# A change to a kernel

A Trainium2 kernel in raw Bass. Each change is traced through the code before it is run; then its result is given, and at the end why.

## The inputs

From the reference program:

~~~python
kernel_name = 'mk_adaln_d2_jaxref_r8_1b7aad'
~~~

The reference program's inputs, by name, type and shape:

~~~text
L0_attn_x: float32 [2, 1024, 128]
L0_attn_Wq: float32 [128, 128]
L0_attn_Wk: float32 [128, 128]
L0_attn_Wv: float32 [128, 128]
L0_ffn_cn_w1: float32 [128, 128]
L0_ffn_cn_b1: float32 [128]
L0_ffn_cn_w2: float32 [128, 64]
L0_ffn_cn_b2: float32 [64]
L0_ffn_cn_w3: float32 [64, 32]
L0_ffn_cn_b3: float32 [32]
L0_ffn_cn_w4: float32 [32, 1]
L0_ffn_cn_b4: float32 [1]
L0_ffn_gc_w1: float32 [128, 64]
L0_ffn_gc_b1: float32 [64]
L0_ffn_gc_w2: float32 [64, 32]
L0_ffn_gc_b2: float32 [32]
L0_ffn_gc_w3: float32 [32, 1]
L0_ffn_gc_b3: float32 [1]
L0_ffn_adaptive_range: float32 [1]
L0_c: float32 [2, 128]
L0_wmod: float32 [128, 768]
L1_attn_norm_w: float32 [2, 128]
L1_attn_in_proj_w: float32 [2, 512, 128]
L1_attn_conv_w: float32 [2, 256, 4]
L1_attn_conv_b: float32 [2, 256]
L1_attn_x_proj_w: float32 [2, 40, 256]
L1_attn_dt_w: float32 [2, 256, 8]
L1_attn_dt_b: float32 [2, 256]
L1_attn_A_log: float32 [2, 256, 16]
L1_attn_Dp: float32 [2, 256]
L1_attn_out_w: float32 [2, 128, 256]
L1_ffn_ln_gamma: float32 [128]
L1_ffn_ln_beta: float32 [128]
L1_ffn_router_w: float32 [128, 8]
L1_ffn_gate_up_w: float32 [8, 128, 1024]
L1_ffn_down_w: float32 [8, 512, 128]
L1_ffn_shared_gate_up_w: float32 [128, 256]
L1_ffn_shared_down_w: float32 [128, 128]
L1_c: float32 [2, 128]
L1_wmod: float32 [128, 768]
~~~

## The kernel

This version passes the check below. Parts that the changes do not touch are left out, as marked.

~~~python
from contextlib import ExitStack
from itertools import count
import numpy as np
import concourse.bass as bass
from concourse import mybir
F32 = mybir.dt.float32
BF16 = mybir.dt.bfloat16
U32 = mybir.dt.uint32
ALU = mybir.AluOpType
ACT = mybir.ActivationFunctionType
AX_X = mybir.AxisListType.X
P = 128
NB = 2
S = 1024
D = 128
TOK = NB * S
NT = TOK // P
TB = S // P
CH = 512
NC = TOK // CH
H, HD = 16, 8
BH = NB * H
DI, DS, DTR, KW = 256, 16, 8, 4
NBLK = DI // P
NL = 2
E, FF = 8, 512
FB = FF // P
EPS = 1e-5
BETA = 0.6
CPL_COLS = ("cn_b1", "cn_b2", "cn_b3", "cn_w4", "cn_b4", "gc_b1", "gc_b2", "gc_w3", "gc_b3", "adaptive_range")
_keys = count()
class Track:
    def __init__(self, ctx, nc, engine, name):
        self.engine = engine
        self.sem = ctx.enter_context(nc.semaphore(f"done_{name}"))
        self.n = 0
        self.key = next(_keys)
        self.seen = {}
    def __call__(self, instruction):
        instruction.then_inc(self.sem, 1)
        self.n += 1
        return (self.sem, self.n, self.key)
    def need(self, *marks):
        for mark in marks:
            if mark is None:
                continue
            sem, n, key = mark
            if self.seen.get(key, 0) < n:
                self.engine.wait_ge(sem, n)
                self.seen[key] = n
    def last(self):
        return (self.sem, self.n, self.key) if self.n else None
class Arrival:
    def __init__(self, ctx, nc, name):
        self.sem = ctx.enter_context(nc.semaphore(name))
        self.n = 0
        self.key = next(_keys)
    def __call__(self, instruction):
        instruction.then_inc(self.sem, 16)
        self.n += 16
    def mark(self):
        return (self.sem, self.n, self.key)
class Event:
    def __init__(self, ctx, nc, name, engine, before=0, credit=32):
        self.sem = ctx.enter_context(nc.semaphore(name))
        self.credit = credit
        engine.sem_inc(self.sem, credit - before)
    def __call__(self, instruction, by=1):
        instruction.then_inc(self.sem, by)
        return instruction
    def wait(self, engine, count):
        engine.wait_ge(self.sem, count + self.credit)
class Banks:
    def __init__(self, tensors):
        self.tensors = tensors
        self.free = [()] * len(tensors)
        self.at = 0
    def take(self, writer):
        k = self.at % len(self.tensors)
        self.at += 1
        writer.need(*self.free[k])
        return k, self.tensors[k]
    def release(self, k, *marks):
        self.free[k] = marks
def build(nc, A, out):
    ctx = ExitStack()
    with ctx:
        V = Track(ctx, nc, nc.vector, "vector")
        S_ = Track(ctx, nc, nc.scalar, "scalar")
        G = Track(ctx, nc, nc.gpsimd, "gpsimd")
        T = Track(ctx, nc, nc.tensor, "tensor")
        Q = Track(ctx, nc, nc.sync, "sync")
        K = Kernel(nc, ctx, A, out, V, S_, G, T, Q)
# ... lines 94 to 99 left out
class Kernel:
    def __init__(self, nc, ctx, A, out, V, S_, G, T, Q):
        self.nc, self.ctx, self.A, self.out = nc, ctx, A, out
        self.V, self.S, self.G, self.T, self.Q = V, S_, G, T, Q
        self.tracks = (V, S_, G, T)
        self.serial = 0
    def sb(self, scope, name, shape, dt=F32):
        return scope.enter_context(self.nc.sbuf_tensor(name, shape, dt))
    def banks(self, scope, name, n, dt=F32):
        return Banks([scope.enter_context(self.nc.psum_tensor(f"{name}{k}", [P, CH], dt)) for k in range(n)])
    def settle(self):
        for t in self.tracks + (self.Q,):
            t.need(*[o.last() for o in self.tracks])
    def constants(self):
        nc, A, ctx = self.nc, self.A, self.ctx
# ... lines 115 to 193 left out
    def rstd(self, ts, src, scale, *marks):
        nc, G = self.nc, self.G
        G.need(self.m_half, *marks)
        a = G(nc.gpsimd.tensor_scalar(self.ve[:, ts], src, scale, EPS, ALU.mult, ALU.add))
        G.need(a)
        return G(nc.gpsimd.tensor_tensor(self.rs[:, ts], self.ve[:, ts], self.half[:, ts], ALU.pow))
# ... lines 200 to 218 left out
    def parts(self):
        cuts = (0, TB, 3 * TB // 2, NT)
        return [(t, e, slice(at, to), at // TB) for t, e, at, to in
                zip((self.V, self.V, self.G), (self.nc.vector, self.nc.vector, self.nc.gpsimd), cuts, cuts[1:])]
    def add_gated(self, src, l, i, marks):
        done = []
        for eng, e, ts, b in self.parts():
            n = ts.stop - ts.start
            eng.need(*marks[ts])
            row = self.mrow[l][:, b, i:i + 1, :].to_broadcast([P, n, D])
            m = eng(e.tensor_tensor(src[:, ts, :], src[:, ts, :], row, ALU.mult))
            eng.need(m)
            done += [eng(e.tensor_tensor(self.X[:, ts, :], self.X[:, ts, :], src[:, ts, :], ALU.add))] * n
        return done
# ... lines 233 to 256 left out
    def attention(self):
        nc, A, V, S_, G, T, Q = self.nc, self.A, self.V, self.S, self.G, self.T, self.Q
        with ExitStack() as scope:
            sb = lambda n, s, d=F32: self.sb(scope, n, s, d)
            parts = nc.dram_tensor("qk_parts", (2, 3, BH, HD, S), BF16, kind="Internal").ap()
# ... lines 262 to 269 left out
            NS = 4
# ... lines 271 to 281 left out
            KR, KM = 96, 99
# ... lines 283 to 297 left out
            ring_mm = ev("ring_mm", nc.tensor, 33)
# ... lines 299 to 305 left out
            ND = 12
            ORDER = ("EBEBBQBEBEBOBQTBEBEBDBQBEBEBBQB", "EBEBBQBEBEBBQTBEBEBBQBEBEBOBQDB")
            SC = float(HD) ** -0.5
            def load(h, s):
                s2_mm.wait(nc.sync, 8 * (h - 3))
                for i in range(3):
                    loaded[s](nc.sync.dma_start(kp[s][24 * i:24 * i + 24, :],
                                                parts[1][:, bass.ds(h, 1)].rearrange("p a d t -> (p a) d t")), 16)
                    for j in range(3):
                        loaded[s](nc.sync.dma_start(qp[s][24 * i + 8 * j:24 * i + 8 * j + 8, :],
                                                    parts[0][i, bass.ds(h, 1)].rearrange("a d t -> (a d) t")), 16)
            normed = self.layer_norm(self.X, (self.in_x.mark(),) * NT)
            with ExitStack() as pre:
                ring = self.banks(pre, "pre_ps", 8)
                self.mod_cols(0, ring)
                rows = [self.mod_rows_of(0, ring)]
                ht = self.turn(ring, normed, lambda b: self.mcol[0][:, 1, b:b + 1],
                               lambda b: self.mcol[0][:, 0, b:b + 1], (self.m_col,))
                p = [self.sb(pre, f"part{i}", [P, 2, TOK], BF16) for i in range(3)]
                rest = self.sb(pre, "part_rest", [P, 2, TOK])
# ... lines 326 to 328 left out
                for c in range(NC):
                    cs = slice(c * CH, (c + 1) * CH)
                    T.need(ht[c])
                    for side in range(2):
                        k, ps = ring.take(T)
                        mm = T(nc.tensor.matmul(ps[:], w[:, side, :], self.HT[:, cs], start=True, stop=True))
                        S_.need(mm)
                        a = S_(nc.scalar.activation(p[0][:, side, cs], ps[:], ACT.Copy))
# ... lines 337 to 345 left out
                    if c % 2:
                        b = c // 2
                        for side in range(2):
                            Q.need(*wrote[side, c], *wrote[side, c - 1])
                            for i in range(3):
                                to_dram[b](nc.sync.dma_start(
                                    parts[side, i, b * H:(b + 1) * H].rearrange("h d t -> (h d) t"),
                                    p[i][:, side, b * S:(b + 1) * S]))
                    k, ps = ring.take(T)
                    for j in range(4):
                        tile = 4 * c + j
                        mm = nc.tensor.matmul(ps[:, j * P:(j + 1) * P], self.HT[:, tile * P:(tile + 1) * P],
                                              w[:, 2, :], start=True, stop=True)
                    mm = T(mm)
                    S_.need(mm)
# ... lines 361 to 374 left out
            sc1 = scope.enter_context(nc.psum_tensor("score_q", [P, 2, CH], F32))
            sc2 = scope.enter_context(nc.psum_tensor("score_k", [P, 2, 2, CH], F32))
            avp = scope.enter_context(nc.psum_tensor("av_ps", [P, 2, CH], F32))
            class Ring:
                PAIR = 2 * (2 * TB + 1)
                base, p = -33, 0
                def step(self):
                    g, bank = self.base + self.p, (self.p + self.odd) % 2
                    self.p += 1
                    ring_read.wait(nc.tensor, g - 1)
                    return g, bank
                def enter(self, base, odd):
                    self.base, self.p, self.odd = base, 0, odd
                def here(self):
                    return self.base + self.p
            ring = Ring()
            def max_score(h, s, turn, j):
                if j == 0:
                    loaded[s].wait(nc.tensor, 16 * ND * (turn + 1))
                    split.wait(nc.vector, 5 * (h - 1))
                qt, kh = j // 2, j % 2
                g, bank = ring.step()
                ring_mm(nc.tensor.matmul(sc1[:, bank, :], qp[s][0:KR, qt * P:(qt + 1) * P],
                                         kp[s][0:KR, kh * CH:(kh + 1) * CH], start=True, stop=True))
                ring_mm.wait(nc.vector, g + 1)
                ring_read(nc.vector.tensor_reduce(mx[s % 2][:, qt, kh:kh + 1], sc1[:, bank, :], AX_X, ALU.max))
            def max_part(h, s, k, start):
                z, o, e = mx[s % 2], ms[s % 2], nc.gpsimd
                if k:
                    split.wait(e, 5 * h + k)
                    if k == 1:
                        ring_mm.wait(e, start)
                else:
                    ring_read.wait(nc.vector, start)
                split((lambda: nc.vector.tensor_reduce(nm[:], z[:], AX_X, ALU.max, negate=True),
                       lambda: e.tensor_copy(o[:, 0, :], nm[:]),
                       lambda: e.tensor_tensor(nr[:], nm[:], o[:, 0, :], ALU.subtract),
                       lambda: e.tensor_copy(o[:, 1, :], nr[:]),
                       lambda: e.tensor_tensor(o[:, 2, :], nr[:], o[:, 1, :], ALU.subtract))[k]())
            def max_turn(h, s, turn):
                split.wait(nc.tensor, 5 * h + 5)
                g, bank = ring.step()
                mtp = sc1[:, bank, 0:64].bitcast(BF16)
                ring_mm(nc.tensor.transpose(mtp[0:3 * TB, :], ms[s % 2][:].rearrange("p a k -> p (a k)"),
                                            self.identb[:]))
                ring_mm.wait(nc.vector, g + 1)
                max_in[(s - 2) % NS].wait(nc.vector, 48 * ((turn if s >= 2 else turn - 1) + 1))
                ring_read(nc.vector.tensor_copy(mt[s % 2][:], mtp[0:3 * TB, :]))
                ring_read.wait(nc.sync, g + 1)
                for i in range(3):
                    max_in[s](nc.sync.dma_start(
                        qp[s][96 + i:97 + i, :].rearrange("a (k q) -> a k q", k=TB),
                        mt[s % 2][TB * i:TB * i + TB, :]), 16)
            def put_v(h, s):
                av_mm.wait(nc.gpsimd, 4 * (h - 1))
                v_put(nc.gpsimd.tensor_copy(va[s % 2][:, :, 16 * (s % 2):16 * (s % 2) + HD],
                                            vt[:, bass.ds(h, 1), :, :].rearrange("p a k d -> p (a k) d")))
            def exp_pair(h, s, turn, r):
# ... lines 433 to 436 left out
                for j in range(2):
                    mm = nc.tensor.matmul(sc2[:, r % 2, j, :], kp[s][0:KM, (kt + j) * P:(kt + j + 1) * P],
                                          qp[s][0:KM, qh * CH:(qh + 1) * CH], start=True, stop=True)
                s2_mm(mm)
                if r % 2 == 0:
# ... lines 442 to 445 left out
            def av_quad(h, s, u, pair):
                if u == 0:
                    v_put.wait(nc.tensor, h + 1)
                if s % 2 == 0 and u % 2 == 0:
                    divided.wait(nc.tensor, 2 * pair - 1 + u // 2)
                exped.wait(nc.tensor, 8 * h + 2 * u + 2)
                for j in range(4):
                    mm = nc.tensor.matmul(avp[32 * j:32 * j + 32, u // 2, :], va[s % 2][:, 4 * (u % 2) + j, :],
                                          pt[u % 2][:, j, :], start=(s % 2 == 0 and u % 2 == 0),
                                          stop=(s % 2 == 1 and u % 2 == 1))
                av_mm(mm)
            def av_evac(h, qh, pair):
                av_mm.wait(nc.scalar, 4 * h + 2 * qh + 2)
                out_mm.wait(nc.scalar, 2 * pair - 1 + qh)
                av_out(nc.scalar.activation(ot[qh][:], avp[:, qh, :], ACT.Copy))
            def out_rows(qh):
                return avp[:, qh, 0:P].rearrange("p (k c) -> p k c", c=32)
            def out_turn(pair, qh):
                av_out.wait(nc.tensor, 2 * pair + 1 + qh)
                for k in range(4):
                    mm = nc.tensor.matmul(out_rows(qh)[:, k, :], ot[qh][:, k * P:(k + 1) * P], sel[:],
                                          start=True, stop=True)
                out_mm(mm)
            def divide(pair, qh):
                res = out_rows(qh).rearrange("p k (a c) -> p k a c", a=2)
                divided.wait(nc.vector, 2 * pair - 1 + qh)
                out_mm.wait(nc.vector, 2 * pair + 1 + qh)
                recips(nc.vector.reciprocal(rc[qh][:], res[:, :, :, HD]))
                recips.wait(nc.vector, 2 * pair + 1 + qh)
                divided(nc.vector.tensor_tensor(
                    ox[:, bass.ds(2 * pair + 2, 2), 4 * qh:4 * qh + 4, :].rearrange("p a k d -> p k a d"),
                    res[:, :, :, 0:HD], rc[qh][:][:, :, :, None].to_broadcast([P, 4, 2, HD]), ALU.mult))
            def head(h, s, turn, pair, ahead=3):
# ... lines 479 to 484 left out
                for step in ORDER[s % 2]:
# ... lines 486 to 489 left out
                    elif step == "B":
                        if ahead >= 2:
                            max_score(h + 2, s2, t2, n)
                        if ahead >= 1 and n < 5:
                            max_part(h + 1, s1, n, start)
                    elif step == "T" and ahead >= 1:
                        max_turn(h + 1, s1, t1)
                    elif step == "Q" and n == 0:
                        av_quad(h - 1, s - 1, 3, pair - 1)
                        if s % 2 == 0:
# ... lines 500 to 521 left out
            LOOPS = BH // NS - 1
# ... lines 523 to 551 left out
    def coupling(self):
        nc, A, V, S_, G, T, Q = self.nc, self.A, self.V, self.S, self.G, self.T, self.Q
        with ExitStack() as scope:
# ... lines 555 to 580 left out
            U = self.HT
# ... lines 582 to 617 left out
            def twisted(c):
                k, ps = ring.take(T)
                turned[c] = k, ps, T(nc.tensor.matmul(ps[:], twist[:], U[:, c * CH:(c + 1) * CH],
                                                      start=True, stop=True))
            def couple(c):
                cs = slice(c * CH, (c + 1) * CH)
                b = c // 2
                k, ps, mm = turned[c]
                V.need(marks[c])
                m = V(nc.vector.tensor_scalar(cp[c][:], cp[c][:], alpha[:], beta[:, b:b + 1], ALU.mult, ALU.add))
                V.need(m, mm)
                m = V(nc.vector.tensor_tensor(cp[c][:], ps[:], cp[c][:], ALU.mult))
                ring.release(k, m)
                V.need(m)
                m = V(nc.vector.tensor_tensor(U[:, cs], U[:, cs], cp[c][:], ALU.add))
                ready[c] = (m,)
            def activate(k, ps, mm, func, dst, net_bias, scale=1.0):
                S_.need(mm)
                m = S_(nc.scalar.activation(dst[:], ps[:], func, bias=net_bias[:], scale=scale))
                ring.release(k, m)
                return m
            for cycle in range(3):
                marks = [None] * NC
                for c in range(NC):
                    k, ps = ring.take(T)
                    T.need(*ready[c])
                    mm = T(nc.tensor.matmul(ps[:], wt["cn_w1"][:], U[:, c * CH:(c + 1) * CH], start=True, stop=True))
                    marks[c] = activate(k, ps, mm, ACT.Gelu, h1[c], bs["cn", 1])
                if cycle == 0:
                    means = context(1, mean, g1, means)
                half = []
                for pair in range(2):
                    k, ps = ring.take(T)
                    for j in range(2):
                        T.need(marks[2 * pair + j])
                        mm = nc.tensor.matmul(ps[j * 64:j * 64 + 64, :], wt["cn_w2"][:], h1[2 * pair + j][:],
                                              start=True, stop=True)
                    half.append(activate(k, ps, T(mm), ACT.Gelu, h2[pair], bs["cn", 2]))
                twisted(0)
# ... lines 657 to 661 left out
                for c in range(NC):
                    rows = slice(c % 2 * 64, c % 2 * 64 + 64)
                    mm = nc.tensor.matmul(ps[c * 32:c * 32 + 32, :], wt["cn_w3x2"][rows, :], h2[c // 2][rows, :],
                                          start=True, stop=True)
                m = activate(k, ps, T(mm), ACT.Gelu, h3, bs["cn", 3])
                twisted(2)
# ... lines 668 to 670 left out
                for c in range(NC):
                    k, ps = ring.take(T)
                    rows = slice(c * 32, c * 32 + 32)
                    mm = T(nc.tensor.matmul(ps[:], wlast["cn"][rows, :], h3[rows, :], start=True, stop=True))
                    S_.need(*ready[c])
                    marks[c] = activate(k, ps, mm, ACT.Tanh, cp[c], blast["cn"], 0.5)
# ... lines 677 to 694 left out
    def mod_rows(self, dst, src, l, shift, marks):
        nc, V, G = self.nc, self.V, self.G
        done = []
        for eng, e, ts, b in self.parts():
            n = ts.stop - ts.start
            eng.need(self.m_row, *marks[ts])
            row = lambda i: self.mrow[l][:, b, i:i + 1, :].to_broadcast([P, n, D])
            m = eng(e.tensor_tensor(dst[:, ts, :], src[:, ts, :], row(shift + 1), ALU.mult))
            eng.need(m)
            done += [eng(e.tensor_tensor(dst[:, ts, :], dst[:, ts, :], row(shift), ALU.add))] * n
        return done
    def mamba(self):
        nc, A, V, S_, G, T, Q = self.nc, self.A, self.V, self.S, self.G, self.T, self.Q
        with ExitStack() as scope:
            sb = lambda n, s, d=F32: self.sb(scope, n, s, d)
            R2 = 2 * DS
            in_w = Arrival(scope, nc, "in_mamba")
            def load(name, shape, src, dt=F32):
                t = sb(name, shape, dt)
                in_w(nc.sync.dma_start(t[:], src))
                return t
            nw = load("norm_w", [P, NL], A["norm_w"])
            cb = load("conv_b", [P, NL, NBLK], A["conv_b"])
            cwc = load("conv_w", [P, NL, KW], A["conv_w_last"])
            dp = load("d_skip", [P, NL, NBLK], A["Dp"])
            am = load("a_log", [P, NL, NBLK, DS], A["A_log"])
            ow = load("out_w", [P, NBLK, NL, D], A["out_wT"])
            rowsel = load("row_ident", [3 * R2, R2], A["k_rows"])
            iw = sb("in_w", [P, NL, 2 * DI])
            csb = [sb(f"c_row{s}", [P, S]) for s in range(2)]
            cw = [csb[0][:].rearrange("p (j e) -> p j e", j=KW), sb("tap_w", [P, KW, DI])[:]]
            xw = sb("x_proj_w", [P, NBLK, NL, 3 * R2 + DTR])
            LOW = slice(3 * R2, 3 * R2 + DTR)
            dtw = sb("dt_w", [3 * R2 + DTR + 1, NL, DI])
            in_w(nc.scalar.dma_start(dtw[LOW], A["dt_wT"]))
            in_w(nc.scalar.dma_start(dtw[3 * R2 + DTR:], A["dt_b"]))
            for l in range(NL):
                in_w(nc.sync.dma_start(iw[:, l, :], A["in_wT"][l]))
                in_w(nc.scalar.dma_start(cw[l], A["conv_wT"][l:l + 1].to_broadcast([P, KW, DI])))
                in_w(nc.sync.dma_start(xw[:, :, l, LOW], A["xp_wT"][:, :, l, 0:DTR]))
                for r in range(3):
                    in_w(nc.sync.dma_start(xw[:, :, l, r * R2:(r + 1) * R2], A["xp_wT"][:, :, l, DTR:DTR + R2]))
            sel = sb("row_select", [3 * R2, R2, P], BF16)
            xm = sb("x_mamba", [P, NT, D])
            flat = sb("momentum", [P, NBLK * 2 * S])
            hp = flat[:, 0:NB * (S + KW - 1)].rearrange("p (b t) -> p b t", b=NB)
            xb = sb("x_inner", [P, NBLK, NB, S])
            zs = sb("silu_z", [P, NBLK, NB, S])
            delta = sb("delta", [P, NBLK, NB, S])
            du = sb("delta_x", [P, NBLK, NB, S])
            dr = sb("delta_low", [3 * R2 + DTR + 1, TOK])
            bcr = csb[1][0:3 * R2, 0:CH]
            bcm = sb("bc_mid", [3 * R2, CH], BF16)
            bc = sb("bc_parts", [3 * R2, TOK], BF16)
            ddiag = sb("d_diag", [P, NBLK, P])
            beta = sb("momentum_beta", [P, S])
            bsb = [sb(f"b_row{s}", [P, S]) for s in range(2)]
            da = [sb(f"decay{s}", [P, NBLK, S]) for s in range(2)]
            mi = [flat[:, s * NBLK * S:(s + 1) * NBLK * S].rearrange("p (k t) -> p k t", k=NBLK) for s in range(2)]
            hh = self.HT[:].rearrange("p (k t) -> p k t", k=NBLK)
            yp = [self.N[:].rearrange("p a d -> p (a d)").rearrange("p (k t) -> p k t", k=NBLK)]
            G.need(G(nc.gpsimd.memset(beta[:], BETA)))
            m_ones = G(nc.gpsimd.memset(dr[3 * R2:, :], 1.0))
            G.need(m_ones)
            normed = self.layer_norm(self.X)
# ... lines 760 to 764 left out
            V.need(in_w.mark(), m_a)
            for l in range(NL):
                m_taps = V(nc.vector.tensor_tensor(cw[l], cw[l],
                                                   iw[:, l:l + 1, 0:DI].to_broadcast([P, KW, DI]), ALU.mult))
            V(nc.vector.tensor_scalar(am[:].rearrange("p l k n -> p (l k n)"),
                                      am[:].rearrange("p l k n -> p (l k n)"), -1.0, None, ALU.mult))
            G.need(in_w.mark())
            G(nc.gpsimd.tensor_copy(sel[:], rowsel[:][:, :, None].to_broadcast([3 * R2, R2, P])))
            v = locals()
            for l in range(NL):
                with ExitStack() as pre:
                    ring = self.banks(pre, f"m{l}_ps", 4)
                    wide = Banks([pre.enter_context(nc.psum_tensor(f"m{l}_wide{k}", [P, S], F32)) for k in range(2)])
                    if l:
                        xm_ready = self.mamba_out(l - 1, ring, v, done)
                    rms = self.rms_stats(xm, xm_ready) if l else first_rms
                    self.mamba_inputs(l, ring, wide, v, xm_ready, rms)
                done = self.mamba_scan(l, v)
            with ExitStack() as post:
                xm_ready = self.mamba_out(NL - 1, self.banks(post, "m_out", 4), v, done)
                self.x_ready = self.add_gated(xm, 1, 2, xm_ready)
                self.settle()
    def rms_stats(self, xm, ready):
# ... lines 788 to 790 left out
        for c in range(NC):
# ... lines 792 to 794 left out
            V.need(a)
            a = V(nc.vector.tensor_reduce(ssq[:, ts], N[:, ts, :], AX_X, ALU.add))
            if c % 2:
                ts = slice(4 * c - 4, 4 * c + 4)
                roots.append(self.rstd(ts, ssq[:, ts], 1.0 / D, a))
        return roots
    def mamba_inputs(self, l, ring, wide, v, xm_ready, rms):
        nc, V, S_, G, T = self.nc, self.V, self.S, self.G, self.T
        xm, hp, xb, zs, delta, du, dr, bc = (v[n] for n in ("xm", "hp", "xb", "zs", "delta", "du", "dr", "bc"))
        iw, xw, cw, cb, dtw, nw, LOW = (v[n] for n in ("iw", "xw", "cw", "cb", "dtw", "nw", "LOW"))
        R2 = 2 * DS
        N = self.N
        V.need(*xm_ready)
# ... lines 808 to 815 left out
        V.need(v["in_w"].mark())
        ht = self.turn(ring, normed, lambda b: nw[:, l:l + 1], None, (v["in_w"].mark(),),
                       to=lambda c: hp[:, chunk[c][0], KW - 1 + chunk[c][1]:KW - 1 + chunk[c][1] + CH])
        T.need(v["in_w"].mark(), v["m_taps"], v["m_ones"], pads)
        conv, low, ws = {}, {}, {}
        for blk in range(NBLK):
            G(nc.gpsimd.tensor_scalar(v["ddiag"][:, blk, :], self.ident[:], v["dp"][:, l, blk:blk + 1], None, ALU.mult))
        def inner_last(c):
            b, off = chunk[c]
            blk = NBLK - 1
            xin = v["da"][b][:].rearrange("p k t -> p (k t)")
            acc = v["mi"][1][:, blk, (c % 2) * CH:(c % 2 + 1) * CH]
            k, ps = ring.take(T)
            S_.need(T(nc.tensor.matmul(ps[:], iw[:, l, blk * P:(blk + 1) * P],
                                       hp[:, b, KW - 1 + off:KW - 1 + off + CH], start=True, stop=True)))
            m = S_(nc.scalar.activation(xin[:, KW - 1 + off:KW - 1 + off + CH], ps[:], ACT.Copy))
            ring.release(k, m)
            V.need(m, conv[blk, c - 2] if c > 1 else None)
            m = V(nc.vector.tensor_scalar(acc, xin[:, off:off + CH], v["cwc"][:, l, 0:1], None, ALU.mult))
            for j in range(1, KW):
                V.need(m)
                m = V(nc.vector.scalar_tensor_tensor(out=acc, in0=xin[:, off + j:off + j + CH],
                                                     scalar=v["cwc"][:, l, j:j + 1], in1=acc,
                                                     op0=ALU.mult, op1=ALU.add))
            def finish():
                S_.need(m)
                conv[blk, c] = S_(nc.scalar.activation(xb[:, blk, b, off:off + CH], acc, ACT.Silu,
                                                       bias=cb[:, l, blk:blk + 1]))
            return finish
        def inner(c, blk):
            b, off = chunk[c]
            T.need(ht[c])
            k, ps = ring.take(T)
            for j in range(KW):
                mm = nc.tensor.matmul(ps[:], cw[l][:, j, blk * P:(blk + 1) * P], hp[:, b, off + j:off + j + CH],
                                      start=(j == 0), stop=(j == KW - 1))
            S_.need(T(mm))
            conv[blk, c] = S_(nc.scalar.activation(xb[:, blk, b, off:off + CH], ps[:], ACT.Silu,
                                                   bias=cb[:, l, blk:blk + 1]))
            ring.release(k, conv[blk, c])
        def gate(c):
            b, off = chunk[c]
            for blk in range(NBLK):
                k, ps = ring.take(T)
                mm = T(nc.tensor.matmul(ps[:], iw[:, l, DI + blk * P:DI + (blk + 1) * P],
                                        hp[:, b, KW - 1 + off:KW - 1 + off + CH], start=True, stop=True))
                S_.need(mm)
                ring.release(k, S_(nc.scalar.activation(zs[:, blk, b, off:off + CH], ps[:], ACT.Silu)))
        def project(c):
            b, off = chunk[c]
            cs = slice(c * CH, (c + 1) * CH)
            T.need(*[conv[blk, c] for blk in range(NBLK)])
            k, ps = ring.take(T)
            for blk in range(NBLK):
                mm = nc.tensor.matmul(ps[0:3 * R2 + DTR, :], xw[:, blk, l, :], xb[:, blk, b, off:off + CH],
                                      start=(blk == 0), stop=(blk == NBLK - 1))
            mm = T(mm)
            S_.need(mm)
            S_(nc.scalar.activation(dr[LOW, cs], ps[LOW, :], ACT.Copy))
            low[c] = S_.last()
            a = S_(nc.scalar.activation(bc[:, cs], ps[0:3 * R2, :], ACT.Copy))
            V.need(a)
            rest, mid = v["bcr"], v["bcm"]
            a = V(nc.vector.tensor_tensor(rest[:], ps[0:3 * R2, :], bc[:, cs], ALU.subtract))
            ring.release(k, a)
            V.need(a)
            a = V(nc.vector.tensor_copy(mid[:], rest[:]))
            V.need(a)
            V(nc.vector.tensor_copy(bc[R2:2 * R2, cs], mid[R2:2 * R2, :]))
            a = V(nc.vector.tensor_tensor(bc[2 * R2:, cs], rest[2 * R2:, :], mid[2 * R2:, :], ALU.subtract))
            V.need(a)
        def softplus(b):
            T.need(low[2 * b], low[2 * b + 1])
            for blk in range(NBLK):
                k, ps = wide.take(T)
                for c in range(2):
                    mm = nc.tensor.matmul(ps[:, c * CH:(c + 1) * CH], dtw[3 * R2:, l, blk * P:(blk + 1) * P],
                                          dr[3 * R2:, b * S + c * CH:b * S + (c + 1) * CH], start=True, stop=True)
                mm = T(mm)
                out, w = delta[:, blk, b, :], du[:, blk, b, :]
                S_.need(mm)
                a = S_(nc.scalar.activation(out, ps[:], ACT.Abs))
                S_.need(a)
                x_ = S_(nc.scalar.activation(out, out, ACT.Exp, scale=-1.0))
                V.need(x_)
                a = V(nc.vector.tensor_scalar(w, out, 1.0, None, ALU.add))
                V.need(a)
                a = V(nc.vector.scalar_tensor_tensor(out=out, in0=w, scalar=-1.0, in1=out,
                                                     op0=ALU.add, op1=ALU.subtract))
                V.need(a)
                a = V(nc.vector.scalar_tensor_tensor(out=out, in0=ps[:], scalar=0.0, in1=out,
                                                     op0=ALU.max, op1=ALU.subtract))
                wide.release(k, a)
                ws[blk, b] = a
        def delta_end(b):
            for blk in range(NBLK):
                out, w = delta[:, blk, b, :], du[:, blk, b, :]
                S_.need(ws[blk, b])
                ln = S_(nc.scalar.activation(w, w, ACT.Ln))
                V.need(ln, ws[blk, b])
                a = V(nc.vector.tensor_tensor(out, out, w, ALU.add))
                eng, e = (G, nc.gpsimd) if b == 0 else (V, nc.vector)
                eng.need(a, conv[blk, 2 * b], conv[blk, 2 * b + 1])
                eng(e.tensor_tensor(w, out, xb[:, blk, b, :], ALU.mult))
        for c in range(NC):
            finish = inner_last(c)
            inner(c, 0)
            finish()
            if c:
                project(c - 1)
            if c == 3:
                softplus(0)
        gate(0)
        project(3)
        delta_end(0)
        softplus(1)
        for c in range(1, NC):
            gate(c)
        up_to_here = (ws[0, 1], ws[1, 1], S_.last(), T.last(), G.last())
        delta_end(1)
        for t in (T, S_, G, V):
            t.need(*up_to_here)
    def mamba_out(self, l, ring, v, rows_left):
        nc, V, T = self.nc, self.V, self.T
        xm, zs, ow = (v[n] for n in ("xm", "zs", "ow"))
        done = []
        last_y = V.last()
        rows_left()
        for c in range(NC):
            if c == NC - NC // NB:
                T.need(last_y)
            k, ps = ring.take(T)
            for j in range(4):
# ... lines 949 to 952 left out
                                          ow[:, blk, l, :], start=(blk == 0), stop=(blk == NBLK - 1))
            mm = T(mm)
            V.need(mm)
            x4 = xm[:, 4 * c:4 * c + 4, :].rearrange("p k d -> p (k d)")
            m = V(nc.vector.tensor_tensor(x4, x4, ps[:], ALU.add))
            ring.release(k, m)
            done += [m] * 4
        return done
    def mamba_scan(self, l, v):
        nc, V, S_, G, T = self.nc, self.V, self.S, self.G, self.T
        with ExitStack() as scope:
            bps = scope.enter_context(nc.psum_tensor(f"b{l}", [P, S], F32))
            cps = scope.enter_context(nc.psum_tensor(f"c{l}", [P, S], F32))
            yps = scope.enter_context(nc.psum_tensor(f"y{l}", [P, NBLK, S], F32))
            ev = lambda n, e: Event(scope, nc, f"{n}{l}", e)
            b_mm, c_mm = ev("b_mm", nc.tensor), ev("c_mm", nc.tensor)
            b_out, c_out = ev("b_out", nc.scalar), ev("c_out", nc.scalar)
            decay, mom = ev("decay", nc.scalar), ev("mom", nc.gpsimd)
            vs, hs, ys = ev("v_scan", nc.vector), ev("h_scan", nc.vector), ev("y_mul", nc.vector)
            yg = ev("y_mul_g", nc.gpsimd)
            GC = 320
            ysum, gated = ev("y_sum", nc.tensor), ev("gated", nc.vector)
            xb, zs, delta, du, bc, sel = (v[n] for n in ("xb", "zs", "delta", "du", "bc", "sel"))
            am, bsb, csb, da, mi, hh, yp = (v[n] for n in ("am", "bsb", "csb", "da", "mi", "hh", "yp"))
            beta = v["beta"]
            def skip(b):
                gated.wait(nc.tensor, 2 * b)
                for blk in range(NBLK):
                    for c in range(2):
                        nc.tensor.matmul(yps[:, blk, c * CH:(c + 1) * CH], v["ddiag"][:, blk, :],
                                         xb[:, blk, b, c * CH:(c + 1) * CH], start=True, stop=False,
                                         skip_group_check=True)
            def gate(b):
                ysum.wait(nc.vector, DS * (b + 1))
                count = V if b == NB - 1 else gated
                for blk in range(NBLK):
                    count(nc.vector.tensor_tensor(zs[:, blk, b, :], zs[:, blk, b, :], yps[:, blk, :], ALU.mult))
            def rows(b, n):
                g = b * DS + n
                for ps, r, done, left in ((bps, n, b_mm, b_out), (cps, n + DS, c_mm, c_out)):
                    left.wait(nc.tensor, g)
                    for c in range(2):
                        mm = nc.tensor.matmul(ps[:, c * CH:(c + 1) * CH],
                                              sel[:, bass.ds(r, 1), :].rearrange("k a p -> k (a p)"),
                                              bc[:, b * S + c * CH:b * S + (c + 1) * CH], start=True, stop=True)
                    done(mm)
            def copies(b, n, s):
                g = b * DS + n
                b_mm.wait(nc.scalar, g + 1)
                mom.wait(nc.scalar, 2 * (g - 1))
                b_out(nc.scalar.activation(bsb[s][:], bps[:], ACT.Copy))
                c_mm.wait(nc.scalar, g + 1)
                ys.wait(nc.scalar, 2 * (g - 1))
                yg.wait(nc.scalar, g - 1)
                c_out(nc.scalar.activation(csb[s][:], cps[:], ACT.Copy))
                hs.wait(nc.scalar, 2 * (g - 1))
                for blk in range(NBLK):
                    decay(nc.scalar.activation(da[s][:, blk, :], delta[:, blk, b, :], ACT.Exp,
                                               scale=am[:, l, blk, bass.ds(n, 1)]))
            def products(b, n, s):
                g = b * DS + n
                b_out.wait(nc.gpsimd, g + 1)
                hs.wait(nc.gpsimd, 2 * (g - 1))
                for blk in range(NBLK):
                    mom(nc.gpsimd.tensor_tensor(mi[s][:, blk, :], du[:, blk, b, :], bsb[s][:], ALU.mult))
            def scans(b, n, s, opening=False):
                g = b * DS + n
                for blk in range(NBLK):
                    mom.wait(nc.vector, 2 * g + blk + 1)
# ... lines 1022 to 1030 left out
                c_out.wait(nc.vector, g + 1)
                ysum.wait(nc.vector, g)
                for blk, end in ((0, S), (1, GC)):
                    hs.wait(nc.vector, 2 * g + blk + 1)
                    ys(nc.vector.tensor_tensor(yp[0][:, blk, 0:end], hh[:, blk, 0:end], csb[s][:, 0:end], ALU.mult))
            def y_rest(b, n, s):
                g = b * DS + n
                c_out.wait(nc.gpsimd, g + 1)
                ysum.wait(nc.gpsimd, g)
                hs.wait(nc.gpsimd, 2 * g + 2)
                yg(nc.gpsimd.tensor_tensor(yp[0][:, 1, GC:], hh[:, 1, GC:], csb[s][:, GC:], ALU.mult))
            def sums(b, n, last=False):
                g = b * DS + n
                for blk in range(NBLK):
                    ys.wait(nc.tensor, 2 * g + blk + 1)
                    if blk:
                        yg.wait(nc.tensor, g + 1)
                    for c in range(2):
                        mm = nc.tensor.matmul(yps[:, blk, c * CH:(c + 1) * CH], self.ident[:],
                                              yp[0][:, blk, c * CH:(c + 1) * CH], start=False, stop=last,
                                              skip_group_check=True)
                ysum(mm)
            def state(b, n, s):
                peeled = isinstance(n, int)
                ahead = lambda k: divmod(b * DS + n + k, DS) if peeled else (b, n + k)
                if ahead(2)[0] < NB:
                    rows(*ahead(2))
                copies(b, n, s)
                if ahead(1)[0] < NB:
                    products(*ahead(1), 1 - s)
                opening = peeled and n == 0 and b > 0
                scans(b, n, s, opening)
                y_rest(b, n, s)
                if opening:
                    skip(b)
                sums(b, n, peeled and n == DS - 1)
            rows(0, 0)
            rows(0, 1)
            skip(0)
            products(0, 0, 0)
            for b in range(NB):
                first = 2 * min(b, 1)
                for n in range(first):
                    state(b, n, n % 2)
                with nc.Fori(0, DS // 2 - 1 - first // 2) as i:
                    for s in range(2):
                        state(b, 2 * i + first + s, s)
                for n in (DS - 2, DS - 1):
                    state(b, n, n % 2)
            gate(NB - 1)
        def rows_left():
            b_out.wait(nc.tensor, NB * DS)
            c_out.wait(nc.tensor, NB * DS)
            gated.wait(nc.tensor, 2 * (NB - 1))
        return rows_left
    def experts(self):
        nc, A, V, S_, G, T, Q = self.nc, self.A, self.V, self.S, self.G, self.T, self.Q
        with ExitStack() as scope:
            sb = lambda n, s, d=F32: self.sb(scope, n, s, d)
            in_w = Arrival(scope, nc, "in_experts")
            gam, bet = sb("ln_gamma", [P, 1]), sb("ln_beta", [P, 1])
# ... lines 1092 to 1109 left out
            act = [sb(f"hidden{i}", [P, FB, CH]) for i in range(2)]
            got = [Event(scope, nc, f"weights_in{s}", nc.sync) for s in range(2)]
            gu_mm = Event(scope, nc, "gu_mm", nc.tensor)
            clip, gate, hid = (Event(scope, nc, n, e) for n, e in
# ... lines 1114 to 1116 left out
            def fetch(e, s):
                dn_mm.wait(nc.sync, NC * (e - 1))
                got[s](nc.sync.dma_start(gu[s][:], A["gate_up_w"][bass.ds(e, 1)].rearrange("a d f -> (a d) f")), 16)
                got[s](nc.sync.dma_start(dn[s][:], A["down_w"][bass.ds(e, 1)].rearrange("a p k d -> (a p) k d")), 16)
            normed = self.layer_norm(self.X, self.x_ready)
            h_ready = self.mod_rows(hm, self.N, 1, 3, normed)
# ... lines 1123 to 1127 left out
            with ExitStack() as pre:
                ring = self.banks(pre, "moe_ps", 8)
                S_.need(in_w.mark())
                ht = self.turn(ring, normed, lambda b: gam[:], lambda b: bet[:], (in_w.mark(),))
                T.need(in_w.mark())
                hidden, opened = [None] * NC, []
                def shared_up(c):
                    cs = slice(c * CH, (c + 1) * CH)
                    T.need(ht[c])
                    kg, pg = ring.take(T)
                    mg = T(nc.tensor.matmul(pg[:], sgu[:, 0:P], self.HT[:, cs], start=True, stop=True))
                    ku, pu = ring.take(T)
                    mu = T(nc.tensor.matmul(pu[:], sgu[:, P:2 * P], self.HT[:, cs], start=True, stop=True))
                    V.need(mg, hidden[c - 2] if c > 1 else None)
                    m = V(nc.vector.tensor_scalar(gc[c % 2][:], pg[:], -10.0, 10.0, ALU.max, ALU.min))
                    ring.release(kg, m)
                    S_.need(m)
# ... lines 1145 to 1201 left out
            gups = scope.enter_context(nc.psum_tensor("gate_up_ps", [P, 3, 2, CH], F32))
            dps = scope.enter_context(nc.psum_tensor("down_ps", [P, 2, CH], F32))
            Q.need(m_zero)
            def step_up(u, i, s, c, f, kf, behind):
                st = FB * u + f
                if c == 0 and f == 0:
                    got[s].wait(nc.tensor, 32 * (i + 1))
                hid.wait(nc.tensor, st - behind)
                for j in range(2):
                    mm = nc.tensor.matmul(gups[:, kf, j, :], gu[s][:, j * FF + f * P:j * FF + (f + 1) * P],
                                          self.HT[:, c * CH:(c + 1) * CH], start=True, stop=True)
                gu_mm(mm)
                k2 = f % 2
                gu_mm.wait(nc.vector, st + 1)
                gate.wait(nc.vector, st - 1)
                clip(nc.vector.tensor_scalar(gc[k2][:], gups[:, kf, 0, :], -10.0, 10.0, ALU.max, ALU.min))
                clip.wait(nc.scalar, st + 1)
                hid.wait(nc.scalar, st - 1)
                gate(nc.scalar.activation(sg[k2][:], gc[k2][:], ACT.Silu))
            def step_hid(u, c, f, kf):
                st = FB * u + f
                gate.wait(nc.vector, st + 1)
                dn_mm.wait(nc.vector, u - 1)
                hid(nc.vector.tensor_tensor(act[c % 2][:, f, :], sg[f % 2][:], gups[:, kf, 1, :], ALU.mult))
            def down(u, s, c):
                hid.wait(nc.tensor, FB * (u + 1))
                summed.wait(nc.tensor, 4 * (u - 1))
                for j in range(4):
                    for f in range(FB):
                        mm = nc.tensor.matmul(dps[:, c % 2, j * P:(j + 1) * P], act[c % 2][:, f, j * P:(j + 1) * P],
                                              dn[s][:, f, :], start=(f == 0), stop=(f == FB - 1))
                dn_mm(mm)
            def add_up(u, e1, c):
                dn_mm.wait(nc.vector, u + 1)
                for j in range(4):
                    t = 4 * c + j
                    summed.wait(nc.vector, 4 * u)
                    summed(nc.vector.scalar_tensor_tensor(
                        out=acc[:, t, :], in0=dps[:, c % 2, j * P:(j + 1) * P],
                        scalar=comb[:, bass.ds(e1, 1), t], in1=acc[:, t, :], op0=ALU.mult, op1=ALU.add))
            def body(i, experts, fetch_next):
                k = 0
                late = None
                for s in range(2):
                    e = experts[s]
                    for c in range(NC):
                        u = NC * e + c
                        for f in range(FB):
                            step_up(u, i, s, c, f, k % 3, 1 if k < 2 else 2)
                            if late:
                                step_hid(*late)
                            late = (u, c, f, k % 3)
                            if f == 1:
                                down(u - 1, s if c else 1 - s, (c - 1) % NC)
                                add_up(u - 1, e + 1 if c else e, (c - 1) % NC)
                                if c == 0 and fetch_next[s]:
                                    fetch(e + 1, 1 - s)
                            k += 1
                step_hid(*late)
            fetch(0, 0)
            with nc.Fori(0, E // 2 - 1) as i:
                body(i, (2 * i, 2 * i + 1), (True, True))
            body(E // 2 - 1, (E - 2, E - 1), (True, False))
            u = NC * E - 1
            down(u, 1, NC - 1)
            add_up(u, E, NC - 1)
            summed.wait(nc.vector, 4 * NC * E)
            summed.wait(nc.gpsimd, 4 * NC * E)
            self.add_gated(acc, 1, 5, [None] * NT)
            self.settle()
    def store(self):
        nc, Q = self.nc, self.Q
        with ExitStack() as scope:
            stored = Arrival(scope, nc, "stored")
            for b in range(NB):
                stored(nc.sync.dma_start(self.out[b].rearrange("(k p) d -> p k d", p=P),
                                         self.X[:, b * TB:(b + 1) * TB, :]))
            nc.sync.wait_ge(stored.sem, stored.n)
_NAMES = ["WqT", "WkT", "WvT", "cn_w1", "cn_w2", "cn_w3", "cn_w4", "cn_b1", "cn_b2", "cn_b3", "cn_b4",
          "gc_w1", "gc_w2", "gc_w3", "gc_b1", "gc_b2", "gc_b3"]
def _layout(inputs):
    f = {k: np.ascontiguousarray(v) for k, v in inputs.items()}
    a = {"L0_attn_x": f["L0_attn_x"]}
    for l in range(2):
        a[f"cT{l}"] = f[f"L{l}_c"].T
        a[f"L{l}_wmod"] = f[f"L{l}_wmod"]
    for n in "qkv":
        a[f"W{n}T"] = f[f"L0_attn_W{n}"].T
    for n in ("cn_w1", "cn_w2", "gc_w1", "gc_w2"):
        a[n] = f[f"L0_ffn_{n}"]
    a["cn_w3x2"] = np.tile(f["L0_ffn_cn_w3"], (2, 1))
    a["cpl_cols"] = np.stack([np.resize(f[f"L0_ffn_{n}"], P) for n in CPL_COLS], axis=1)
    m = {k[8:]: f[k] for k in f if k.startswith("L1_attn_")}
    a["norm_w"] = m["norm_w"].T
    a["in_wT"] = m["in_proj_w"].transpose(0, 2, 1)
    a["conv_wT"] = m["conv_w"].reshape(NL, DI, KW).transpose(0, 2, 1)
    a["conv_b"] = m["conv_b"].reshape(NL, NBLK, P).transpose(2, 0, 1)
    a["xp_wT"] = m["x_proj_w"].transpose(2, 0, 1).reshape(NBLK, P, NL, DTR + 2 * DS).transpose(1, 0, 2, 3)
    a["conv_w_last"] = m["conv_w"].reshape(NL, NBLK, P, KW)[:, NBLK - 1].transpose(1, 0, 2)
    a["dt_wT"] = m["dt_w"].transpose(2, 0, 1)
    a["dt_b"] = m["dt_b"][None]
    a["A_log"] = m["A_log"].reshape(NL, NBLK, P, DS).transpose(2, 0, 1, 3)
    a["Dp"] = m["Dp"].reshape(NL, NBLK, P).transpose(2, 0, 1)
    a["out_wT"] = m["out_w"].transpose(2, 0, 1).reshape(NBLK, P, NL, D).transpose(1, 0, 2, 3)
    a["ln_gamma"] = f["L1_ffn_ln_gamma"][:, None]
    a["ln_beta"] = f["L1_ffn_ln_beta"][:, None]
    a["router_w"] = f["L1_ffn_router_w"]
    a["gate_up_w"] = f["L1_ffn_gate_up_w"]
    a["down_w"] = f["L1_ffn_down_w"].reshape(E, FB, P, D).transpose(0, 2, 1, 3)
    a["shared_gate_up_w"] = f["L1_ffn_shared_gate_up_w"]
    a["shared_down_w"] = f["L1_ffn_shared_down_w"]
    eye = np.eye(P, dtype=np.float32)
    a["k_ident"] = eye
    a["k_groupsum"] = np.tile(np.eye(32, dtype=np.float32), (4, 1))
    twist = np.zeros((P, P), np.float32)
    for to, frm, sign in ((0, 2, 1.0), (1, 3, -1.0), (2, 0, -1.0), (3, 1, 1.0)):
        twist[32 * frm + np.arange(32), 32 * to + np.arange(32)] = sign
    a["k_twist"] = twist
    a["k_rows"] = np.tile(np.eye(2 * DS, dtype=np.float32), (3, 1))
    a["k_iota"] = np.tile(np.arange(E, dtype=np.float32), (P, 1))
    return {k: np.ascontiguousarray(v) for k, v in a.items()}
def kernel(**inputs):
    import concourse.bacc as bacc
    from concourse.bass_utils import run_bass_kernel_spmd
    nc = bacc.Bacc("TRN2", target_bir_lowering=False, num_devices=1)
    arrays = _layout(inputs)
    args = {n: nc.dram_tensor(f"in_{n}", a.shape, mybir.dt.from_np(a.dtype), kind="ExternalInput").ap()
            for n, a in arrays.items()}
    out = nc.dram_tensor("out", (NB, S, D), F32, kind="ExternalOutput").ap()
    build(nc, args, out)
    r = run_bass_kernel_spmd(nc, [{f"in_{n}": a for n, a in arrays.items()}], core_ids=[0])
    return r.results[0]["out"]
~~~

## The check

Each version is built for the chip and then run in the instruction-level simulator with its race detector on. The run must end, and the outputs must be finite and agree with the reference within bounds. A version can fail by a data race, a semaphore race, a deadlock, NaN or inf, wrong values, a read of memory that it has not written, or a refusal by the build. The simulator fills memory that was never written with NaN and refuses most reads of bytes that still belong to an earlier tile.

## Change 1, to the kernel above

~~~diff
--- before.py
+++ after.py
@@ -728,12 +728,10 @@
             dtw = sb("dt_w", [3 * R2 + DTR + 1, NL, DI])
             in_w(nc.scalar.dma_start(dtw[LOW], A["dt_wT"]))
             in_w(nc.scalar.dma_start(dtw[3 * R2 + DTR:], A["dt_b"]))
+            in_w(nc.sync.dma_start(iw[:], A["in_wT"]))
+            in_w(nc.sync.dma_start(xw[:], A["xp_wT"]))
             for l in range(NL):
-                in_w(nc.sync.dma_start(iw[:, l, :], A["in_wT"][l]))
                 in_w(nc.scalar.dma_start(cw[l], A["conv_wT"][l:l + 1].to_broadcast([P, KW, DI])))
-                in_w(nc.sync.dma_start(xw[:, :, l, LOW], A["xp_wT"][:, :, l, 0:DTR]))
-                for r in range(3):
-                    in_w(nc.sync.dma_start(xw[:, :, l, r * R2:(r + 1) * R2], A["xp_wT"][:, :, l, DTR:DTR + R2]))
             sel = sb("row_select", [3 * R2, R2, P], BF16)
             xm = sb("x_mamba", [P, NT, D])
             flat = sb("momentum", [P, NBLK * 2 * S])
@@ -920,11 +918,11 @@
         for c in range(NC):
             finish = inner_last(c)
             inner(c, 0)
+            if c == 3:
+                softplus(0)
             finish()
             if c:
                 project(c - 1)
-            if c == 3:
-                softplus(0)
         gate(0)
         project(3)
         delta_end(0)
@@ -971,6 +969,7 @@
             vs, hs, ys = ev("v_scan", nc.vector), ev("h_scan", nc.vector), ev("y_mul", nc.vector)
             yg = ev("y_mul_g", nc.gpsimd)
             GC = 320
+            whole = ev("y_whole", nc.tensor)
             ysum, gated = ev("y_sum", nc.tensor), ev("gated", nc.vector)
             xb, zs, delta, du, bc, sel = (v[n] for n in ("xb", "zs", "delta", "du", "bc", "sel"))
             am, bsb, csb, da, mi, hh, yp = (v[n] for n in ("am", "bsb", "csb", "da", "mi", "hh", "yp"))
@@ -983,9 +982,9 @@
                                          xb[:, blk, b, c * CH:(c + 1) * CH], start=True, stop=False,
                                          skip_group_check=True)
             def gate(b):
-                ysum.wait(nc.vector, DS * (b + 1))
                 count = V if b == NB - 1 else gated
                 for blk in range(NBLK):
+                    whole.wait(nc.vector, NBLK * b + blk + 1)
                     count(nc.vector.tensor_tensor(zs[:, blk, b, :], zs[:, blk, b, :], yps[:, blk, :], ALU.mult))
             def rows(b, n):
                 g = b * DS + n
@@ -1049,7 +1048,11 @@
                         mm = nc.tensor.matmul(yps[:, blk, c * CH:(c + 1) * CH], self.ident[:],
                                               yp[0][:, blk, c * CH:(c + 1) * CH], start=False, stop=last,
                                               skip_group_check=True)
+                    if last and blk < NBLK - 1:
+                        whole(mm)
                 ysum(mm)
+                if last:
+                    whole(nc.tensor.nop())
             def state(b, n, s):
                 peeled = isinstance(n, int)
                 ahead = lambda k: divmod(b * DS + n + k, DS) if peeled else (b, n + k)
@@ -1277,8 +1280,6 @@
                 stored(nc.sync.dma_start(self.out[b].rearrange("(k p) d -> p k d", p=P),
                                          self.X[:, b * TB:(b + 1) * TB, :]))
             nc.sync.wait_ge(stored.sem, stored.n)
-_NAMES = ["WqT", "WkT", "WvT", "cn_w1", "cn_w2", "cn_w3", "cn_w4", "cn_b1", "cn_b2", "cn_b3", "cn_b4",
-          "gc_w1", "gc_w2", "gc_w3", "gc_b1", "gc_b2", "gc_b3"]
 def _layout(inputs):
     f = {k: np.ascontiguousarray(v) for k, v in inputs.items()}
     a = {"L0_attn_x": f["L0_attn_x"]}
@@ -1293,10 +1294,11 @@
     a["cpl_cols"] = np.stack([np.resize(f[f"L0_ffn_{n}"], P) for n in CPL_COLS], axis=1)
     m = {k[8:]: f[k] for k in f if k.startswith("L1_attn_")}
     a["norm_w"] = m["norm_w"].T
-    a["in_wT"] = m["in_proj_w"].transpose(0, 2, 1)
+    a["in_wT"] = m["in_proj_w"].transpose(2, 0, 1)
     a["conv_wT"] = m["conv_w"].reshape(NL, DI, KW).transpose(0, 2, 1)
     a["conv_b"] = m["conv_b"].reshape(NL, NBLK, P).transpose(2, 0, 1)
-    a["xp_wT"] = m["x_proj_w"].transpose(2, 0, 1).reshape(NBLK, P, NL, DTR + 2 * DS).transpose(1, 0, 2, 3)
+    xp = m["x_proj_w"].transpose(2, 0, 1).reshape(NBLK, P, NL, DTR + 2 * DS).transpose(1, 0, 2, 3)
+    a["xp_wT"] = np.concatenate([xp[..., DTR:]] * 3 + [xp[..., :DTR]], axis=-1)
     a["conv_w_last"] = m["conv_w"].reshape(NL, NBLK, P, KW)[:, NBLK - 1].transpose(1, 0, 2)
     a["dt_wT"] = m["dt_w"].transpose(2, 0, 1)
     a["dt_b"] = m["dt_b"][None]
~~~

### Trace

1. The hunks, in order.
- Loads: `iw` and `xw` are each filled by one `nc.sync` DMA instead of slices per `l`. `in_w` counts fewer increments.
- `softplus(0)` at `c == 3` moves before `finish()` and `project(2)`. It touches `wide`, `delta`, `du` and the V/S/T marks.
- A new Event `whole` on the tensor engine, one per `mamba_scan`.
- `gate(b)` drops `ysum.wait(nc.vector, DS * (b + 1))` and waits on `whole` at `NBLK * b + blk + 1` for each block.
- `sums` adds `whole(mm)` after block 0 when `last`, and `whole(nc.tensor.nop())` after `ysum(mm)`.
- `_NAMES` is deleted.
- `_layout`: `in_wT` is transposed `(2, 0, 1)`, and `xp_wT` becomes a concatenation.

2. Does the `iw` load match its tile? The tile is `[P, NL, 2 * DI]` = [128, 2, 512]. The old array was [NL, D, 2DI], sliced by `[l]` into [128, 512]. The new one is [D, NL, 2DI] = [128, 2, 512], with the same element at (d, l, e). Each partition receives 4 KiB contiguously. Shapes and values agree.

3. Does `xw` match? The tile is [128, 2, 2, 104], since 3*32 + 8 = 104. `xp` is [P, NBLK, NL, 40]. Three copies of columns 8..39 give 96 columns, then columns 0..7 give 8. Old slices: `r * R2:(r + 1) * R2` took `DTR:DTR + R2` = 8..39, and `LOW` = 96..103 took 0..7. The results are identical.

4. Do the `in_w` waits still cover everything? `in_w.mark()` is read after all loads, and `n` adds 16 per call. T, V and G each wait for the full total, so both the sync and scalar queues must have landed. The combined total can be met only by all completions. Closed.

5. Is `_NAMES` still needed? The printed `_layout` and `kernel` never use it. Part of `build` is left out, but nothing printed refers to it.

6. Does the moved `softplus(0)` have its inputs? At c=0 nothing is projected, at c=1 `project(0)` sets `low[0]`, at c=2 `project(1)` sets `low[1]`. At c=3 `T.need(low[2 * b], low[2 * b + 1])` asks for `low[0]` and `low[1]`, both present.

7. Can `finish()` for c=3 be harmed? It reads `acc`, in `mi[1]`, and writes `xb` block 1. `softplus(0)` writes `delta[:, blk, 0, :]` and `du[:, blk, 0, :]`, separate tiles. `finish` closes over its own `m` from `inner_last`, and `S_.need(m)` remains. `conv[1, 3]` is recorded before `project(3)`, which runs later.

8. Could the move form a cycle? T issues the softplus matmuls once `low[1]` is done; S waits on them; V waits on S. None needs `conv[1, 3]`. The `wide` tensors have two slots for two blocks, and `wide.release(k, a)` names the V reader, so `softplus(1)` waits for it. `project(2)` comes later on all engines. No cycle.

9. The counts of `whole`. Its initial `sem_inc` adds 32. For b=0, `sums` at n=15 adds 1 on block 0's last matmul (33) and 1 by the nop (34). `gate(0)` waits for 33 then 34. For b=1, increments give 35 and 36, and `gate(1)` waits for 35 and 36. Middle states (n=7, say) have `last` false and add none. The counts match, so no deadlock from arithmetic. `ysum` still gets 1 per state, 32 in total.

10. Block 0: does `whole(mm)` cover its two matmuls? The increment sits on the c=1 matmul. Matmuls complete in program order, as the Trainium skill's TensorE page states, so c=0 is done too. Block 0 occupies two banks of `yps`, block 1 the other two, so V reading block 0 beside TensorE writing block 1 shares no bank. That part holds provided this increment is the one which meets the wait.

11. Block 1: what orders its read after its matmuls? Writer: `nc.tensor.matmul(yps[:, blk, c * CH:(c + 1) * CH], ...)` with blk=1, whose last one increments `ysum`. Reader: `count(nc.vector.tensor_tensor(zs[:, blk, b, :], ..., yps[:, blk, :], ALU.mult))` after `whole.wait(nc.vector, NBLK * b + blk + 1)`. The increment meeting 34 or 36 is on `nc.tensor.nop()`. The Trainium skill's PSUM page gives this exact sequence as unsafe: a nop runs on the sequencer, which waits only for earlier instructions to be dispatched, so the increment can fire with the matmul in flight.

12. Does another wait on V close it? In `gate(1)`, V's last printed `ysum` wait is `ysum.wait(nc.vector, g)` with g=31, which covers state 30 only. The waits of state 31 on `hs` and `c_out` concern inputs. The removed `ysum.wait(nc.vector, 32)` was the one that covered the final matmuls. No wait on the nop's side exists: T does not wait on `ysum` before the nop. So V's read of `yps[:, 1, :]`, bytes and bank alike, is unordered with the last matmuls. For `gate(0)` the call sits in left-out lines, but `gate(NB - 1)` is printed and suffices; layer 0 reaches it first.

13. Can the nop also disturb block 0's wait? If it fires before block 0's last matmul completes, the value 33 or 35 is reached by the nop. The matmuls may all be dispatched and queued, so the early arrival is possible; this makes a secondary semaphore hazard and exposes block 0's read too. It stems from the same nop.

14. Is later reuse harmed? `rows_left` waits `b_out`, `c_out` and `gated`, and `T.need(last_y)` covers V's final gate. Those are unchanged and concern the read's end, not its start.

15. Weighing: the loads, layout and the softplus move close. The remaining fault is the completion signal on a sequencer-only nop, present in the printed final gate of each layer. The overlap is direct: TensorE writes PSUM block 1 while VectorE may read it. A race detector that tracks completion should report that as a data race; a semaphore race on `whole` is the next likeliest form. Survival would need the detector to treat the nop as in order with the matmuls. The forecast is a data race on `yps`.

Verdict before the run: it fails with a data race (chance of passing: 14 in 100).

### Result

The version failed with a semaphore race.

~~~text
SemaphoreRace: DVE (I-4288) waits for semaphore $142 y_whole0 >= 33, which can be met by PE (I-4249) (incremented it to 33) and also by PE (I-4254) (incremented it to 34): on hardware the wait may pass after either.
~~~

## Trying a fix

Step 13 found this: the DVE wait for `y_whole0` >= 33 is block 0's in `gate(0)`; PE I-4249 is `whole(mm)` and I-4254 the nop, whose increment signals no completion. Block 1 needs the matmul's own signal, which `ysum(mm)` already gives.

~~~diff
--- before.py
+++ after.py
@@ -985,5 +985,8 @@
                 count = V if b == NB - 1 else gated
                 for blk in range(NBLK):
-                    whole.wait(nc.vector, NBLK * b + blk + 1)
+                    if blk < NBLK - 1:
+                        whole.wait(nc.vector, (NBLK - 1) * b + blk + 1)
+                    else:
+                        ysum.wait(nc.vector, DS * (b + 1))
                     count(nc.vector.tensor_tensor(zs[:, blk, b, :], zs[:, blk, b, :], yps[:, blk, :], ALU.mult))
             def rows(b, n):
@@ -1052,6 +1055,4 @@
                         whole(mm)
                 ysum(mm)
-                if last:
-                    whole(nc.tensor.nop())
             def state(b, n, s):
                 peeled = isinstance(n, int)
~~~

`whole` now reaches 33 and 34, once per `b`, by block 0's last matmul, and block 1 waits for `ysum` at 16 and 32. The increment to 34 follows `skip(1)`, whose `gated` wait puts it after both waits of `gate(0)`. The counts match and no semaphore is added. The left-out call of `gate(0)` and a fault hidden in the moved `softplus(0)` are the remaining risks, both small. Chance of passing: 90 in 100.

The patched version passed the check.

The pass confirms that the ambiguous wait is gone, and that the moved `softplus(0)` and the merged loads are clean beside it, though no run tested either alone. It was not run on a chip. The patch cures the fault: each wait is met by a matmul's own increment. Block 0's earlier read is kept; what is given up is a second `whole` count, which `ysum` replaces. The printed code has no other nop.

## Why change 1 failed

The Trainium skill's PSUM page gives the rule that decides it: an increment on a nop fires once earlier instructions are dispatched, not completed, so the nop may count before the matmul ahead of it. Before the change, `gate` had the one wait `ysum.wait(nc.vector, DS * (b + 1))`, met by the last matmul of the state. By the skill's rule a chip is exposed too: VectorE could read partial sums or collide with TensorE in a PSUM bank (not run).

The trace in hindsight. Step 13 reached the reported fault, "the value 33 or 35 is reached by the nop", but called it "secondary". Step 15 then ranked the data race on `yps` first, assuming without a check that the detector would speak at block 1's read. In `gate`, block 0's wait comes before block 1's wait and read, and its semaphore has two PE increments of different completion kinds. The ambiguity was thus visible at the first `whole` wait, before any block 1 read.

Step 9 assigned 33 to the matmul and 34 to the nop by issue order, which step 13 undid without reopening the ranking. Step 11 is loose: 34 needs both increments, and whichever lands last meets it. Neither covers block 1's matmuls, so the unordered read in step 12 stands by the skill page, though no run shows it. The patched version does not have it, since it waits on `ysum` for block 1.

To carry over. When a change puts a nop's increment on a semaphore that a matmul also increments, test each wait with the nop landing first, starting with the earliest wait. The ambiguous count can be reported before the data access that it exposes.
